# Addressing of pair-indexed operands in the edge loops: one-hot build, source add, head scoring, source weighting and the PE segment sums

A Trainium2 kernel in raw Bass, reviewed for correctness before it was run.

## The reference

~~~python
import numpy as np
import jax
import jax.numpy as jnp
def _softmax(x, axis=-1):
    return jax.nn.softmax(x, axis=axis)
def _gelu(x):
    return jax.nn.gelu(x, approximate=True)
def _silu(x):
    return jax.nn.silu(x)
def _sigmoid(x):
    return jax.nn.sigmoid(x)
def _layernorm(x, axis=-1, eps=1e-05):
    m = jnp.mean(x, axis=axis, keepdims=True)
    v = jnp.var(x, axis=axis, keepdims=True)
    return (x - m) / jnp.sqrt(v + eps)
def _scatter_add(tgt, idx, src, axis=0):
    return tgt.at[idx].add(src)
def _segment_sum(src, seg, n):
    return jax.ops.segment_sum(src, seg, n)
kernel_name = 'mk_gnn_ffn_d1_gnn_r8_f12121'
def setup_inputs(seed: int=0):
    np.random.seed(seed)
    _w = jnp.asarray
    def _rec_inputs():
        import jax
        import jax.numpy as jnp
        _gk = jax.random.key(seed)
        x = -0.0003019 + 1 * jax.random.normal(jax.random.fold_in(_gk, 1), (1250, 1024), jnp.float32)
        src = jax.random.randint(jax.random.fold_in(_gk, 2), (20000,), 0, 1250, jnp.int32)
        dst = jnp.minimum((1250 * jax.random.uniform(jax.random.fold_in(_gk, 3), (20000,)) ** 2.0).astype(jnp.int32), 9999)
        _o = jnp.argsort(dst, stable=True)
        src = src[_o]
        dst = dst[_o]
        return (x, src, dst)
    x, src, dst = _rec_inputs()
    def _L0_gnn_setup():
        import jax, jax.numpy as jnp
        import numpy as np
        N = 2500
        E = 40000
        IN = 1024
        HID = 256
        H = 4
        D = HID // H
        OUT = 1024
        EPS = 1e-06
        NEG_SLOPE = 0.2
        key = jax.random.key(seed)
        ks = jax.random.split(key, 8)
        x = jax.random.normal(ks[0], (N, IN), dtype=jnp.float32)
        edge_index = jax.random.randint(ks[1], (2, E), 0, N, dtype=jnp.int64)
        s = 0.02
        return {'x': x, 'edge_index': edge_index, 'rms_w': jnp.ones((IN,), dtype=jnp.float32), 'W_down': jax.random.normal(ks[2], (IN, HID), dtype=jnp.float32) * s, 'Wl': jax.random.normal(ks[3], (HID, HID), dtype=jnp.float32) * s, 'Wr': jax.random.normal(ks[4], (HID, HID), dtype=jnp.float32) * s, 'att': jax.random.normal(ks[5], (H, D), dtype=jnp.float32) * s, 'W_up': jax.random.normal(ks[6], (HID, OUT), dtype=jnp.float32) * s}
    _L0_gnn_all = _L0_gnn_setup()
    _L0_gnn_in = {k: v for k, v in _L0_gnn_all.items() if k in ('rms_w', 'W_down', 'Wl', 'Wr', 'att', 'W_up')}
    del _L0_gnn_all
    def _L0_ffn_setup():
        import jax, jax.numpy as jnp
        import numpy as np
        BLOCK = 16
        _GRID = jnp.array([0.0, 0.5, 1.0, 1.5, 2.0, 3.0, 4.0, 6.0], dtype=jnp.float32)
        _MID = jnp.array([0.25, 0.75, 1.25, 1.75, 2.5, 3.5, 5.0], dtype=jnp.float32)
        def fp4_quant_dequant(x):
            shape = x.shape
            xb = x.reshape(shape[:-1] + (shape[-1] // BLOCK, BLOCK))
            scale = jnp.max(jnp.abs(xb), axis=-1, keepdims=True) / 6.0
            scale = jnp.maximum(scale, jnp.float32(1e-12))
            xn = xb / scale
            idx = jnp.searchsorted(_MID, jnp.abs(xn))
            q = _GRID[idx] * jnp.sign(xn) * scale
            return q.reshape(shape)
        def fp4_linear(x, w):
            xq = fp4_quant_dequant(x)
            wq = fp4_quant_dequant(w)
            return jnp.einsum('bsk,nk->bsn', xq, wq)
        key = jax.random.key(seed)
        k1, k2, k3, k4 = jax.random.split(key, 4)
        H, I = (1024, 352)
        x = jax.random.normal(k1, (4, 512, H), dtype=jnp.float32)
        w_gate = jax.random.normal(k2, (I, H), dtype=jnp.float32) * 0.02
        w_up = jax.random.normal(k3, (I, H), dtype=jnp.float32) * 0.02
        w_down = jax.random.normal(k4, (H, I), dtype=jnp.float32) * 0.02
        return {'x': x, 'w_gate': w_gate, 'w_up': w_up, 'w_down': w_down}
    _L0_ffn_all = _L0_ffn_setup()
    _L0_ffn_in = {k: v for k, v in _L0_ffn_all.items() if k in ('w_gate', 'w_up', 'w_down')}
    del _L0_ffn_all
    return {'x': x, 'src': src, 'dst': dst, 'L0_gnn_rms_w': _L0_gnn_in['rms_w'], 'L0_gnn_W_down': _L0_gnn_in['W_down'], 'L0_gnn_Wl': _L0_gnn_in['Wl'], 'L0_gnn_Wr': _L0_gnn_in['Wr'], 'L0_gnn_att': _L0_gnn_in['att'], 'L0_gnn_W_up': _L0_gnn_in['W_up'], 'L0_ffn_w_gate': _L0_ffn_in['w_gate'], 'L0_ffn_w_up': _L0_ffn_in['w_up'], 'L0_ffn_w_down': _L0_ffn_in['w_down']}
def reference(x, src, dst, L0_gnn_rms_w, L0_gnn_W_down, L0_gnn_Wl, L0_gnn_Wr, L0_gnn_att, L0_gnn_W_up, L0_ffn_w_gate, L0_ffn_w_up, L0_ffn_w_down):
    import jax
    import jax.numpy as jnp
    def _L0_gnn_ref(x, edge_index, rms_w, W_down, Wl, Wr, att, W_up):
        import jax, jax.numpy as jnp
        import numpy as np
        N = 2500
        E = 40000
        IN = 1024
        HID = 256
        H = 4
        D = HID // H
        OUT = 1024
        EPS = 1e-06
        NEG_SLOPE = 0.2
        n = x.shape[0]
        ms = jnp.mean(jnp.square(x), axis=-1, keepdims=True)
        x = x * jax.lax.rsqrt(ms + EPS) * rms_w
        x = x @ W_down
        loop = jnp.arange(n, dtype=edge_index.dtype)
        src = jnp.concatenate([edge_index[0], loop])
        dst = jnp.concatenate([edge_index[1], loop])
        xl = (x @ Wl).reshape(n, H, D)
        xr = (x @ Wr).reshape(n, H, D)
        msg = xl[src] + xr[dst]
        act = jnp.where(msg > 0, msg, NEG_SLOPE * msg)
        e = jnp.einsum('ehd,hd->eh', act, att)
        m = jax.ops.segment_max(e, dst, num_segments=n)
        p = jnp.exp(e - m[dst])
        denom = jax.ops.segment_sum(p, dst, num_segments=n)
        alpha = p / (denom[dst] + 1e-16)
        out = jax.ops.segment_sum(alpha[..., None] * xl[src], dst, num_segments=n)
        out = out.reshape(n, HID)
        return out @ W_up
    def _L0_ffn_ref(x, w_gate, w_up, w_down):
        import jax, jax.numpy as jnp
        import numpy as np
        BLOCK = 16
        _GRID = jnp.array([0.0, 0.5, 1.0, 1.5, 2.0, 3.0, 4.0, 6.0], dtype=jnp.float32)
        _MID = jnp.array([0.25, 0.75, 1.25, 1.75, 2.5, 3.5, 5.0], dtype=jnp.float32)
        def fp4_quant_dequant(x):
            shape = x.shape
            xb = x.reshape(shape[:-1] + (shape[-1] // BLOCK, BLOCK))
            scale = jnp.max(jnp.abs(xb), axis=-1, keepdims=True) / 6.0
            scale = jnp.maximum(scale, jnp.float32(1e-12))
            xn = xb / scale
            idx = jnp.searchsorted(_MID, jnp.abs(xn))
            q = _GRID[idx] * jnp.sign(xn) * scale
            return q.reshape(shape)
        def fp4_linear(x, w):
            xq = fp4_quant_dequant(x)
            wq = fp4_quant_dequant(w)
            return jnp.einsum('bsk,nk->bsn', xq, wq)
        gate = fp4_linear(x, w_gate)
        y = fp4_linear(x, w_up)
        h = jax.nn.silu(gate) * y
        return fp4_linear(h, w_down)
    edge_index = jnp.stack([src, dst])
    x = x + _L0_gnn_ref(_layernorm(x, axis=-1), edge_index, L0_gnn_rms_w, L0_gnn_W_down, L0_gnn_Wl, L0_gnn_Wr, L0_gnn_att, L0_gnn_W_up)
    x = x + _L0_ffn_ref(_layernorm(x, axis=-1)[None], L0_ffn_w_gate, L0_ffn_w_up, L0_ffn_w_down)[0]
    return x
_drawn_inputs = setup_inputs
def setup_inputs(seed=0):
    import zlib
    import numpy as np
    out = dict(_drawn_inputs(seed))
    spreads = {'L0_gnn_rms_w': (1.0, 0.6)}
    factors = {'L0_gnn_Wr': 52.599, 'L0_gnn_att': 36.602}
    for name, (base, spread) in spreads.items():
        noise = np.random.default_rng([zlib.crc32(name.encode()), seed]).standard_normal(out[name].shape)
        drawn = base * np.exp(spread * noise) if base else spread * noise
        out[name] = jnp.asarray(drawn.astype(out[name].dtype))
    for name, factor in factors.items():
        out[name] = (out[name] * factor).astype(out[name].dtype)
    return out
~~~

## The kernel before

This version passed the check below.

Parts that the change does not touch are left out, as marked.

~~~python
from contextlib import ExitStack
import concourse.bass as bass
from concourse import mybir
N, IN, HID, H, D = 1250, 1024, 256, 4, 64
E, INTER, FP4 = 20000, 352, 16
P = 128
NB = 10
BN = N // NB
TILES = -(-E // P)
STEPS = TILES + NB - 1
PAIRS = STEPS // 2
PADDED = STEPS + 4
FOURS = -(-STEPS // 4)
KC = IN // P
CH = 2 * BN
CHUNKS = N // CH
W2 = 2 * HID
D1 = D + 1
ROW = H * D1
GU = 2 * INTER
NQ = IN // FP4
NQH = INTER // FP4
EXT = 2 * H + 1
EXT_AT = 16
WORD = 4
BIG = 1e30
FAR = 5000.0
RING = 4
UP_BANKS = ((3, 4), (1, 2))
DOWN_BANKS = (0, 3)
SPLIT = 112
QCOLS = (P, P, INTER - 2 * P)
MAGIC = 1.5 * 2.0 ** 22
class Chain:
    def __init__(self, engine, semaphore):
        self.engine, self.semaphore, self.base, self.k = engine, semaphore, 0, 0
    def link(self, instruction):
        instruction.then_inc(self.semaphore, 1)
        self.k += 1
        self.engine.wait_ge(self.semaphore, self.base + self.k)
    def enter(self, index, each):
        self.before, self.each = self.base + self.k, each
# ... lines 43 to 46 left out
def gnn_ffn(nc, x, xT, src, dst, rms, w_down, w_lr, att, w_up, f_gu, f_down, out, xl_table, gu_table, dn_table):
    fp32, i32 = mybir.dt.float32, mybir.dt.int32
    ALU, ACT, AX = mybir.AluOpType, mybir.ActivationFunctionType, mybir.AxisListType
    ctx = ExitStack()
    with ctx:
        def sb(name, shape, dt=fp32):
            return ctx.enter_context(nc.sbuf_tensor(name, shape, dt))
        def sem(name):
            return ctx.enter_context(nc.semaphore(name))
        arena = sb("arena", [P, STEPS * ROW])
        gathered = arena[:, :].rearrange("p (s f) -> p s f", f=ROW)
        class Cursor:
            def __init__(self, at=0):
                self.at = at
            def take(self, *shape, parts=P):
# ... lines 62 to 87 left out
        QUANTISER_AT = STEPS * ROW - 6 * IN - KC * P
# ... lines 89 to 102 left out
        BACK_STEPS = -(-c1.at // ROW)
# ... lines 104 to 154 left out
        psum = ctx.enter_context(nc.psum_tensor("psum", [P, 8, 512], fp32))
# ... lines 156 to 205 left out
        q_exact_in, q_exact = sem("q_exact_in"), sem("q_exact")
        gathered_in = [sem(f"gathered_in{r}") for r in range(RING)]
        dve_weighed = sem("dve_weighed")
        onehot_ready, onehotT_ready, onehotT_copied, xr_ready, msg_added, act_ready, att_done = (
            sem(n) for n in ("onehot_ready", "onehotT_ready", "onehotT_copied", "xr_ready", "msg_added",
                             "act_ready", "att_done"))
        pairs_ready, pairs_copied, ends_ready, ends_turned, runs_ready, runs_turned, max_ready, max_turned = (
            sem(n) for n in ("pairs_ready", "pairs_copied", "ends_ready", "ends_turned",
                             "runs_ready", "runs_turned", "max_ready", "max_turned"))
        shifted, exp_in, exp_done, weighted_ready, step_summed = (
            sem(n) for n in ("shifted", "exp_in", "exp_done", "weighted_ready", "step_summed"))
        zeros_done = sem("zeros_done")
        wu_in, weights_back, x_back = sem("wu_in"), sem("weights_back"), sem("x_back")
        attended_ready, attended_turned, attended_copied, up_ready, x1_ready = (
            sem(n) for n in ("attended_ready", "attended_turned", "attended_copied", "up_ready", "x1_ready"))
        f_var_ready, f_power_ready, norm_in, normed, x_rounding_in, x_exact, xq_ready, xq_turned, xq_copied = (
            sem(n) for n in ("f_var_ready", "f_power_ready", "norm_in", "normed", "x_rounding_in", "x_exact", "xq_ready",
                             "xq_turned", "xq_copied"))
        gu_ready, gate_read, gu_used, h_rounding_in, h_exact, hq_ready, hq_turned, hq_copied = (
            sem(n) for n in ("gu_ready", "gate_read", "gu_used", "h_rounding_in", "h_exact", "hq_ready", "hq_turned",
                             "hq_copied"))
        down_ready, out_ready, out_stored = sem("down_ready"), sem("out_ready"), sem("out_stored")
        def in_bytes(view):
            return view.bitcast(mybir.dt.uint8)
        def row_at(base, offset, size):
            return in_bytes(base)[:, bass.ds(offset, size * WORD)].bitcast(fp32)
        sums_all = psum[0:BN, 0:5, :].rearrange("p a b -> p (a b)")
        rel_all, score_all, ext_all = rel[:, :], score[:, :, :].rearrange("p s h -> p (s h)"), xr_all[:, 0:STEPS * EXT]
        def group_rows(first, g):
            return row_at(arena[:, :], steps_before(first, 2 * ROW, g), 2 * ROW)
        def steps_before(first, words, g):
            if isinstance(first, int):
                return (first + g) * words * WORD
            counter, groups = first
            return counter * (groups * words * WORD) + g * words * WORD
        def per_head(slot):
            return msg[:, slot, :].rearrange("p (a e) -> p a e", e=D1)
        block = ctx.enter_context(nc.Block())
        FP4_TILES = 6
        DN_TILES = 4
        EARLY_TILES = 3
        def gu_rows(t):
            return P if t < 5 else GU - 5 * P
        WQ_STORES = FP4_TILES + 2 * DN_TILES
        def load_weights(sp, t):
            if t < FP4_TILES:
                n = gu_rows(t)
                sp.dma_start(q_in[0:n, t % 2, :], f_gu[t * P:t * P + n, :]).then_inc(wq_in[t % 2], 16)
            else:
                sp.dma_start(q_in[:, t % 2, 0:2 * INTER].rearrange("p (j i) -> p j i", j=2),
                             f_down.rearrange("(t j p) i -> t p j i", j=2, p=P)[t - FP4_TILES]).then_inc(wq_in[t % 2], 16)
        def store_quantised(sp, t, gu_t):
            sp.wait_ge(wq_copied, 2 * (t + 1))
            if t < FP4_TILES:
                n = gu_rows(t)
                sp.dma_start(gu_t[:, :, t * P:t * P + n], q_turned[:, :, 0:n]).then_inc(wq_stored, 16)
            else:
                at = (t - FP4_TILES) * 2 * P
                sp.dma_start(dn_table[0:2 * P, at:at + 2 * P].rearrange("(c p) n -> p c n", p=P),
                             q_turned[:, 0:4, :].rearrange("p (c j) n -> p c (j n)", c=2)).then_inc(wq_stored, 16)
                sp.dma_start(dn_table[2 * P:INTER, at:at + 2 * P],
                             q_turned[0:QCOLS[2], 4:6, :].rearrange("p j n -> p (j n)")).then_inc(wq_stored, 16)
        @block.sync
        def _(sp):
# ... lines 270 to 309 left out
            with sp.Fori(0, NB) as b:
                sp.wait_ge(out_ready, b + 1)
                one = x1[:, bass.ds(b, 1), :].rearrange("p a f -> p (a f)")
                sp.dma_start(out[bass.ds(b * BN, SPLIT), :], one[0:SPLIT]).then_inc(out_stored, 16)
                sp.dma_start(out[bass.ds(b * BN + SPLIT, BN - SPLIT), :], one[SPLIT:BN]).then_inc(out_stored, 16)
            sp.wait_ge(out_stored, 32 * NB)
        @block.gpsimd
        def _(pool):
            nc.gpsimd.iota(count_i[:, :], pattern=[[1, STEPS]], base=0, channel_multiplier=0).then_inc(iotas_done, 1)
            nc.gpsimd.iota(part_i[:, :], pattern=[[P, 2]], base=0, channel_multiplier=1).then_inc(iotas_done, 1)
            nc.gpsimd.iota(slide_i[:, :], pattern=[[1, P + 3]], base=-1, channel_multiplier=-1).then_inc(iotas_done, 1)
            pool.wait_ge(var_ready, 2)
            nc.gpsimd.tensor_tensor(r_y[:, :], r_a[:, :], r_half[:, :], ALU.pow).then_inc(power_ready, 1)
# ... lines 323 to 325 left out
            for s in range(STEPS):
                if s == QUANTISER_AT // ROW:
                    pool.wait_ge(wq_stored, 16 * WQ_STORES)
                if s >= RING:
                    pool.wait_ge(gathered_in[s % RING], 16 * (s // RING))
                nc.gpsimd.indirect_dma_start(
                    out=gathered[:, s, :], out_offset=None, in_=xl_table[:, :],
                    in_offset=bass.IndirectOffsetOnAxis(ap=idx[:, s:s + 1], axis=0),
                ).then_inc(gathered_in[s % RING], 16)
            pool.wait_ge(f_var_ready, 1)
            nc.gpsimd.tensor_tensor(r_y[:, :], r_a[:, :], r_half[:, :], ALU.pow).then_inc(f_power_ready, 1)
        @block.scalar
        def _(act):
# ... lines 339 to 341 left out
            def turned_out(t):
                for half in range(2):
                    act.wait_ge(wq_turned, 2 * t + half + 1)
                    if t and half == 0:
                        act.wait_ge(wq_stored, 16 * (t if t <= FP4_TILES else FP4_TILES + 2 * (t - FP4_TILES)))
                    if t < FP4_TILES:
                        n = gu_rows(t)
# ... lines 349 to 358 left out
            act.wait_ge(c_ready, 1)
            nc.scalar.activation(cT, bank[4][:, 0:2].unsqueeze(2).broadcast_to([P, 2, BN]), ACT.Copy).then_inc(c_copied, 1)
            act.wait_ge(cw_ready, 1)
            nc.scalar.activation(cW, bank[5][0:BN, :], ACT.Copy).then_inc(cw_copied, 1)
# ... lines 363 to 378 left out
            def leaky(g, slot):
                act.wait_ge(msg_added, g + 1)
                m = per_head(slot)[:, :, 0:D]
                nc.scalar.activation(m, m, ACT.Relu, scale=0.8).then_inc(act_ready, 1)
            act.wait_ge(onehotT_ready, 1)
            onehots_out(0, 0)
            act.wait_ge(onehotT_ready, 2)
            onehots_out(1, 1)
            leaky(0, 0)
            act.wait_ge(onehotT_ready, 3)
            act.wait_ge(xr_ready, 1)
            onehots_out(2, 0)
            leaky(1, 1)
            with act.Fori(0, (PAIRS - 3) // 2) as i:
                for u in range(2):
                    g, slot = 2 * i + 2 + u, u
                    act.wait_ge(onehotT_ready, g + 2)
                    act.wait_ge(xr_ready, g)
                    onehots_out(g + 1, 1 - slot)
                    leaky(g, slot)
# ... lines 399 to 406 left out
            act.wait_ge(exp_in, 1)
            nc.scalar.activation(extras[:, :, 0:H], score[:, :, :], ACT.Exp).then_inc(exp_done, 1)
            nc.scalar.activation(extras[:, :, H:2 * H], extras[:, :, H:2 * H], ACT.Exp, scale=-1.0).then_inc(exp_done, 1)
            def attended_out(b, slot):
                act.wait_ge(attended_turned, b + 1)
# ... lines 412 to 421 left out
            def normalise(b):
                nc.scalar.activation(f_y, x1[:, bass.ds(b, 1), :].rearrange("p a f -> p (a f)"), ACT.Identity,
                                     bias=shift[:, bass.ds(b, 1)], scale=r_y[:, bass.ds(b, 1)]).then_inc(normed, 1)
            def below_x(b):
                act.wait_ge(x_rounding_in, b + 1)
# ... lines 427 to 475 left out
        def _(dve):
# ... lines 477 to 486 left out
            link(nc.vector.tensor_copy(slide[:, :], slide_i[:, :]))
            nc.vector.tensor_scalar(slide[:, :], slide[:, :], 0.0, None, ALU.is_equal).then_inc(idents_done, 1)
            dve.wait_ge(idents_done, 1)
            dve.wait_ge(edges_in, 16 * 6)
# ... lines 491 to 503 left out
            for g in range(2):
                nc.vector.tensor_scalar(chosen[:, g, :], tile_no, part_no[:, g:g + 1], None,
                                        ALU.is_equal).then_inc(chosen_ready, 1)
            dve.wait_ge(chosen_ready, 2)
            link(nc.vector.tensor_tensor(seg[:, :], count_row[:, :], tile_no, ALU.subtract))
# ... lines 509 to 545 left out
            Q_LINKS = 8
# ... lines 547 to 561 left out
            nc.vector.tensor_scalar(r_a[:, :], mean_var[:, :, 1], 1.0 + 1e-6, 1e-11, ALU.mult, ALU.add).then_inc(var_ready, 1)
            nc.vector.tensor_scalar(neg_mean[:, :], mean_var[:, :, 0], -1.0, None, ALU.mult).then_inc(var_ready, 1)
            dve.wait_ge(power_ready, 1)
            link(nc.vector.tensor_tensor(r_t[:, :], r_y[:, :], r_y[:, :], ALU.mult))
# ... lines 566 to 570 left out
            with dve.Fori(0, CHUNKS) as c:
                own.enter(c, 10)
                for u in range(2):
                    block_u = bass.ds(2 * c + u, 1)
                    def heads_of(rows):
                        return rows[:, block_u, :].rearrange("p a (h e) -> p (a h) e", e=D1)[:, :, 0:D]
                    dve.wait_ge(lr_ready, 2 * c + u + 1)
                    nc.vector.scalar_tensor_tensor(centred, cW, neg_mean[:, block_u], bank[2 + u][0:BN, :], ALU.mult,
                                                   ALU.add).then_inc(centred_ready, 1)
                    dve.wait_ge(centred_ready, 2 * c + u + 3)
                    link(nc.vector.tensor_scalar(heads_of(xl_sb), centred[:, 0:HID].rearrange("p (h d) -> p h d", h=H),
                                                 r_y[:, block_u], None, ALU.mult))
                    link(nc.vector.tensor_scalar(heads_of(xr_sb), centred[:, HID:W2].rearrange("p (h d) -> p h d", h=H),
                                                 r_y[:, block_u], None, ALU.mult))
                two = bass.ds(2 * c, 2)
                xl_two = xl_sb[:, two, :].rearrange("p u (h e) -> p (u h) e", e=D1)
                xr_two = xr_sb[:, two, :].rearrange("p u (h e) -> p (u h) e", e=D1)
                att_two = att_row[0:BN, :].rearrange("p (h d) -> p h d", h=H).unsqueeze(1).broadcast_to([BN, 2, H, D])
                def split(a):
                    return a.rearrange("p (u h) d -> p u h d", u=2)
                link(nc.vector.scalar_tensor_tensor(split(weighed_l), split(xl_two[:, :, 0:D]), 0.2, att_two, ALU.mult, ALU.mult))
                link(nc.vector.tensor_reduce(xl_two[:, :, D], weighed_l, AX.X, ALU.add))
                link(nc.vector.tensor_tensor(self_sum, xl_two[:, :, 0:D], xr_two[:, :, 0:D], ALU.add))
                link(nc.vector.tensor_scalar(self_sum, self_sum, 0.8, 0.0, ALU.mult, ALU.max))
                link(nc.vector.tensor_tensor(split(self_sum), split(self_sum), att_two, ALU.mult))
                link(nc.vector.tensor_reduce(self_pos, self_sum, AX.X, ALU.add))
                nc.vector.scalar_tensor_tensor(xr_two[:, :, D], self_pos, -1.0, xl_two[:, :, D], ALU.mult,
                                               ALU.subtract).then_inc(rows_done, 1)
                dve.wait_ge(rows_done, c + 1)
            own.leave(CHUNKS)
            quantise_tiles(range(EARLY_TILES, FP4_TILES + DN_TILES))
            def onehots(g, slot):
                for u in range(2):
                    done = nc.vector.tensor_scalar(onehot[:, slot, u, :], count_row[:, 0:BN],
                                                   rel[:, bass.ds(2 * g + u, 1)], None, ALU.is_equal)
                done.then_inc(onehot_ready, 1)
            def add_source(g, slot, turn):
                dve.wait_ge(xr_ready, g + 1)
                for u in range(2):
                    dve.wait_ge(gathered_in[(2 * slot + u) % RING], turn)
                nc.vector.tensor_tensor(msg[:, slot, :].rearrange("p (u f) -> p u f", u=2),
                                        psum[:, 2 + 2 * slot:4 + 2 * slot, 0:ROW],
                                        gathered[:, bass.ds(2 * g, 2), :], ALU.add).then_inc(msg_added, 1)
            def weigh(g, slot):
                dve.wait_ge(act_ready, g + 1)
                m = per_head(slot)[:, :, 0:D].rearrange("p (u h) d -> p u h d", u=2)
                nc.vector.tensor_tensor(m, m, att_row[:, :].rearrange("p (h d) -> p h d", h=H).unsqueeze(1).broadcast_to(
                    [P, 2, H, D]), ALU.mult).then_inc(dve_weighed, 1)
                dve.wait_ge(dve_weighed, g + 1)
                nc.vector.tensor_reduce(score[:, bass.ds(2 * g, 2), :].rearrange("p u h -> p (u h)"), per_head(slot), AX.X,
                                        ALU.add).then_inc(att_done, 1)
            onehots(0, 0)
            onehots(1, 1)
            add_source(0, 0, 16)
            dve.wait_ge(onehotT_ready, 1)
            onehots(2, 0)
            add_source(1, 1, 16)
            dve.wait_ge(onehotT_ready, 2)
            onehots(3, 1)
            weigh(0, 0)
            with dve.Fori(0, (PAIRS - 3) // 2) as i:
                for u in range(2):
                    g, slot = 2 * i + 2 + u, u
                    dve.wait_ge(att_done, g - 1)
                    add_source(g, slot, 16 * (i + 2))
                    dve.wait_ge(onehotT_ready, g + 1)
                    onehots(g + 2, slot)
                    weigh(g - 1, 1 - slot)
            dve.wait_ge(att_done, PAIRS - 2)
            add_source(PAIRS - 1, 0, 16 * ((PAIRS + 1) // 2))
            weigh(PAIRS - 2, 1)
            weigh(PAIRS - 1, 0)
            dve.wait_ge(pairs_copied, 3)
            link(nc.vector.tensor_tensor(same_l[:, 1:], seg_pair[:, 1:], seg_pair[:, 0:255], ALU.is_equal))
            nc.vector.tensor_copy(carry[:, 0:1], seg_pair[:, 0:1])
            nc.vector.tensor_copy(carry[:, 1:2], seg_pair[:, 255:256]).then_inc(ends_ready, 1)
            dve.wait_ge(ends_turned, 1)
            link(nc.vector.tensor_copy(carry[:, 2:4], bank[3][0:PAIRS, 0:2]))
            link(nc.vector.tensor_tensor(same_l[:, 0:1], carry[:, 0:1], carry[:, 2:3], ALU.is_equal))
            link(nc.vector.tensor_copy(same_r[:, 0:255], same_l[:, 1:]))
            link(nc.vector.tensor_tensor(same_r[:, 255:256], carry[:, 1:2], carry[:, 3:4], ALU.is_equal))
            link(nc.vector.tensor_scalar(seg_last[:, :], same_r, -1.0, 1.0, ALU.mult, ALU.add))
            link(nc.vector.tensor_scalar(gate_l, same_l.unsqueeze(1).broadcast_to([PAIRS, H, 256]), -1.0, BIG, ALU.add, ALU.mult))
            link(nc.vector.tensor_scalar(gate_r, same_r.unsqueeze(1).broadcast_to([PAIRS, H, 256]), -1.0, BIG, ALU.add, ALU.mult))
            link(nc.vector.tensor_copy(carry[:, 4:5], gate_l[:, 0, 0:1]))
            link(nc.vector.tensor_copy(carry[:, 5:6], gate_r[:, 0, 255:256]))
            link(nc.vector.memset(gate_l[:, :, 0:1], -BIG))
            link(nc.vector.memset(gate_r[:, :, 255:256], -BIG))
            link(nc.vector.tensor_tensor(carry[:, 6:7], carry[:, 0:1], carry[:, 1:2], ALU.is_equal))
            link(nc.vector.tensor_scalar(carry[:, 6:7], carry[:, 6:7], -1.0, BIG, ALU.add, ALU.mult))
            link(nc.vector.tensor_tensor(carry[:, 7:8], carry[:, 6:7], carry[:, 4:5], ALU.min))
            link(nc.vector.tensor_tensor(carry[:, 8:9], carry[:, 6:7], carry[:, 5:6], ALU.min))
            def flat(a):
                return a.rearrange("p h e -> p (h e)")
            link(nc.vector.tensor_tensor_scan(flat(m_fwd), flat(gate_l), flat(m_e), -BIG, ALU.add, ALU.max))
            nc.vector.tensor_tensor_scan(flat(m_bwd)[:, ::-1], flat(gate_r)[:, ::-1], flat(m_e)[:, ::-1], -BIG,
# ... lines 667 to 675 left out
            dve.wait_ge(runs_turned, 2)
            link(nc.vector.tensor_scalar(carry[:, 8:12], bank[5][0:PAIRS, 0:H], carry[:, 4:5], None, ALU.add))
            link(nc.vector.tensor_scalar(carry[:, 12:16], bank[5][0:PAIRS, H:2 * H], carry[:, 5:6], None, ALU.add))
            link(nc.vector.tensor_scalar(same_l, seg_pair, carry[:, 0:1], None, ALU.is_equal))
            link(nc.vector.tensor_scalar(same_l, same_l, -1.0, BIG, ALU.add, ALU.mult))
            link(nc.vector.tensor_scalar(same_r, seg_pair, carry[:, 1:2], None, ALU.is_equal))
            link(nc.vector.tensor_scalar(same_r, same_r, -1.0, BIG, ALU.add, ALU.mult))
            link(nc.vector.tensor_tensor(m_fwd, m_fwd, m_bwd, ALU.max))
            for h in range(H):
                link(nc.vector.scalar_tensor_tensor(m_fwd[:, h, :], same_l, carry[:, 8 + h:9 + h], m_fwd[:, h, :],
                                                    ALU.add, ALU.max))
                link(nc.vector.scalar_tensor_tensor(m_fwd[:, h, :], same_r, carry[:, 12 + h:13 + h], m_fwd[:, h, :],
                                                    ALU.add, ALU.max))
            nc.vector.tensor_scalar(m_fwd, m_fwd, 0.0, None, ALU.max).then_inc(max_ready, 1)
            dve.wait_ge(max_turned, 1)
            for n in range(2):
                for h in range(2):
                    link(nc.vector.tensor_copy(
                        extras[:, :, H + 2 * n + h].rearrange("p (q u) -> p u q", u=2),
                        bank[n][:, h * STEPS:(h + 1) * STEPS].rearrange("p (u q) -> p u q", u=2)))
            link(nc.vector.tensor_copy(extras[:, :, 2 * H].rearrange("p (q u) -> p u q", u=2),
                                       bank[2][:, 0:STEPS].rearrange("p (u q) -> p u q", u=2)))
            nc.vector.tensor_tensor(score[:, :, :], score[:, :, :], extras[:, :, H:2 * H], ALU.subtract).then_inc(exp_in, 1)
            dve.wait_ge(exp_done, 2)
            nc.vector.tensor_tensor(extras[:, :, H:2 * H], extras[:, :, H:2 * H],
                                    extras[:, :, 2 * H:EXT].broadcast_to([P, STEPS, H]), ALU.mult).then_inc(shifted, 1)
            def weigh_source(g, slot):
                for u in range(2):
                    nc.vector.tensor_scalar(wide_onehot[:, slot, u, :], count_row[:, 0:BN],
                                            rel[:, bass.ds(2 * g + u, 1)], None, ALU.is_equal)
                rows = gathered[:, bass.ds(2 * g, 2), :].rearrange("p u (h e) -> p u h e", h=H)[:, :, :, 0:D]
                nc.vector.tensor_tensor(
                    rows, rows, extras[:, bass.ds(2 * g, 2), 0:H].unsqueeze(3).broadcast_to([P, 2, H, D]),
                    ALU.mult).then_inc(weighted_ready, 1)
            dve.wait_ge(shifted, 1)
            nc.vector.memset(zeros[0:1, :], 0.0).then_inc(zeros_done, 1)
            for g in range(4):
                weigh_source(g, g)
            with dve.Fori(0, PAIRS // 4 - 1) as i:
                for u in range(4):
                    dve.wait_ge(step_summed, 4 * i + u + 1)
                    weigh_source(4 * i + 4 + u, u)
            for g in range(PAIRS - PAIRS % 4, PAIRS):
                dve.wait_ge(step_summed, g - 3)
                weigh_source(g, g % 4)
            dve.wait_ge(step_summed, PAIRS)
            dve.wait_ge(xl_in, 32)
            sums = bank[5][0:BN, 0:NB * EXT_AT].rearrange("p (b e) -> p b e", e=EXT_AT)[:, :, 0:EXT]
            link(nc.vector.tensor_copy(node_ext[:, :, :], sums))
            own_p = self_rest
            link(nc.vector.tensor_tensor(own_p[:, :, :], node_ext[:, :, H:2 * H],
                                         node_ext[:, :, 2 * H:EXT].broadcast_to([BN, NB, H]), ALU.subtract))
            link(nc.vector.tensor_scalar(own_p[:, :, :], own_p[:, :, :], 1.0, None, ALU.add))
            link(nc.vector.tensor_tensor(self_score[:, :, :], node_ext[:, :, 0:H], own_p[:, :, :], ALU.add))
            link(nc.vector.tensor_scalar(self_score[:, :, :], self_score[:, :, :], 1e-16, None, ALU.add))
            link(nc.vector.reciprocal(self_score[:, :, :], self_score[:, :, :]))
            link(nc.vector.tensor_tensor(merged.rearrange("p b (h d) -> p b h d", h=H),
                                         xl_back[:, :, :].rearrange("p b (h e) -> p b h e", h=H)[:, :, :, 0:D],
                                         own_p[:, :, :].unsqueeze(3).broadcast_to([BN, NB, H, D]),
                                         ALU.mult))
            for n in range(NB // 2):
                done = nc.vector.tensor_tensor(merged[:, 2 * n:2 * n + 2, :], merged[:, 2 * n:2 * n + 2, :],
                                               bank[n][0:BN, :].rearrange("p (b f) -> p b f", b=2), ALU.add)
            link(done)
            def attend(b, slot):
                nc.vector.tensor_tensor(attended[:, slot, :].rearrange("p (h d) -> p h d", h=H),
                                        merged[:, bass.ds(b, 1), :].rearrange("p a (h d) -> p (a h) d", h=H),
                                        self_score[:, bass.ds(b, 1), :].rearrange("p a h -> p (a h)").unsqueeze(2).broadcast_to([BN, H, D]),
                                        ALU.mult).then_inc(attended_ready, 1)
            def first_residual(b, slot):
                one = bass.ds(b, 1)
                for half in range(2):
                    dve.wait_ge(up_ready, 2 * b + half + 1)
# ... lines 749 to 769 left out
            first_residual(NB - 1, 1)
            nc.vector.tensor_scalar(r_a[:, :], mean_var[:, :, 1], 1e-5, None, ALU.add).then_inc(f_var_ready, 1)
            dve.wait_ge(f_power_ready, 1)
            link(nc.vector.tensor_tensor(r_t[:, :], r_y[:, :], r_y[:, :], ALU.mult))
# ... lines 774 to 794 left out
            def second_residual(b):
                for half in range(2):
                    dve.wait_ge(down_ready, 2 * b + half + 1)
                    row = x1[:, bass.ds(b, 1), half * 512:half * 512 + 512].rearrange("p a f -> p (a f)")
                    done = nc.vector.tensor_tensor(row, row, bank[DOWN_BANKS[half]][0:BN, :], ALU.add)
                done.then_inc(out_ready, 1)
            quantise_x(0)
            quantise_x(1)
# ... lines 803 to 814 left out
        def _(pe):
# ... lines 816 to 819 left out
            mm(bank[7][:, 0:STEPS], ones[:, :], passed[:, 0, :], start=True, stop=False)
            mm(bank[7][:, 0:STEPS], ones[0:TILES - P, :], passed[0:TILES - P, 1, :], start=False, stop=True).then_inc(tile_no_ready, 1)
            pe.wait_ge(chosen_ready, 2)
            for t in range(2):
# ... lines 824 to 875 left out
            def turn_onehots(g, slot):
                pe.wait_ge(onehot_ready, g + 1)
                for u in range(2):
                    last = nc.tensor.transpose(bank[slot][0:BN, u * P:(u + 1) * P], onehot[:, slot, u, :], ident)
                last.then_inc(onehotT_ready, 1)
            def target_rows(g, slot, blocks):
                pe.wait_ge(onehotT_copied, g + 1)
                for u in range(2):
                    last = mm(bank[2 + 2 * slot + u][:, 0:ROW], onehotT[:, slot, u, :],
                              xr_all[0:BN, bass.ds(blocks[u] * ROW, ROW)], start=True, stop=True)
                last.then_inc(xr_ready, 1)
            def word_of(n):
                return nc.values_load(four_blocks[0:1, bass.ds(n, 1)], engines=[pe.engine], min_val=0, max_val=0x9999,
                                      skip_runtime_bounds_check_because="every digit is the number of a block")
            def block_times(word, j, bits):
                shift = 4 * j - bits
                moved = word >> shift if shift > 0 else word << -shift if shift < 0 else word
# ... lines 893 to 905 left out
            with pe.Fori(0, (PAIRS - 3) // 2) as i:
                blocks = blocks_of(i + 1)
                for u in range(2):
                    g, slot = 2 * i + 2 + u, u
                    pe.wait_ge(onehotT_copied, g)
                    turn_onehots(g + 1, 1 - slot)
                    pe.wait_ge(msg_added, g - 1)
                    target_rows(g, slot, blocks[2 * u:2 * u + 2])
            pe.wait_ge(msg_added, PAIRS - 2)
            target_rows(PAIRS - 1, 0, blocks_of(FOURS - 1)[0:2])
            pe.wait_ge(att_done, PAIRS)
            pairs = score[:, :, :].rearrange("p (q u) h -> p u h q", u=2)
            for n in range(2):
                for h in range(2):
# ... lines 920 to 927 left out
            pe.wait_ge(ends_ready, 1)
            mm(bank[3][0:PAIRS, 0:1], slide[0:PAIRS, 0:PAIRS], carry[:, 1:2], start=True, stop=True)
            mm(bank[3][0:PAIRS, 1:2], slide[0:PAIRS, 2:PAIRS + 2], carry[:, 0:1], start=True, stop=True).then_inc(ends_turned, 1)
            pe.wait_ge(runs_ready, 1)
            small = ident[0:PAIRS, 0:PAIRS]
            for a, what in enumerate((m_fwd[:, :, 255], m_bwd[:, :, 0], carry[:, 7:8].broadcast_to([PAIRS, H]),
                                      carry[:, 8:9].broadcast_to([PAIRS, H]))):
                last = nc.tensor.transpose(bank[4][0:H, a * PAIRS:(a + 1) * PAIRS], what, small)
            last.then_inc(runs_turned, 1)
            pe.wait_ge(runs_ready, 2)
            nc.tensor.transpose(bank[5][0:PAIRS, 0:H], run_l[:, 0:PAIRS], ident[0:H, 0:H])
            nc.tensor.transpose(bank[5][0:PAIRS, H:2 * H], run_r[:, 1:PAIRS + 1], ident[0:H, 0:H]).then_inc(runs_turned, 1)
            pe.wait_ge(max_ready, 1)
            for n in range(2):
                for h in range(2):
                    for u in range(2):
                        nc.tensor.transpose(bank[n][:, h * STEPS + u * PAIRS:h * STEPS + (u + 1) * PAIRS],
                                            m_fwd[:, 2 * n + h, u * P:(u + 1) * P], small)
            for u in range(2):
                last = nc.tensor.transpose(bank[2][:, u * PAIRS:(u + 1) * PAIRS], seg_last[:, u * P:(u + 1) * P], small)
            last.then_inc(max_turned, 1)
            pe.wait_ge(zeros_done, 1)
            for n in range(6):
                mm(bank[n][:, :], zeros[0:1, 0:P], zeros[0:1, :], start=True, stop=True)
            def sum_step(first, g, slot, word):
                pe.wait_ge(weighted_ready, (first if isinstance(first, int) else first[0] * first[1]) + g + 1)
                for u in range(2):
                    sums_at = block_times(word, 2 * (g % 2) + u, 8)
                    rows = row_at(arena[:, :], steps_before(first, 2 * ROW, g) + u * ROW * WORD, ROW)
                    mm(sums_all[:, bass.ds(sums_at, HID)], wide_onehot[:, slot, u, :],
                       rows.rearrange("p (h e) -> p h e", e=D1)[:, :, 0:D], start=False, stop=True, skip_group_check=True)
                    last = mm(bank[5][0:BN, bass.ds(sums_at >> 4, EXT)], wide_onehot[:, slot, u, :],
                              row_at(ext_all, steps_before(first, 2 * EXT, g) + u * EXT * WORD, EXT),
                              start=False, stop=True, skip_group_check=True)
                last.then_inc(step_summed, 1)
            with pe.Fori(0, PAIRS // 4) as i:
                words = word_of(2 * i), word_of(2 * i + 1)
                for u in range(4):
                    sum_step((i, 4), u, u, words[u // 2])
            first = PAIRS - PAIRS % 4
            words = word_of(FOURS - 2), word_of(FOURS - 1)
            for u in range(3):
                sum_step(first, u, u, words[u // 2])
            def turn_attended(b, slot):
                pe.wait_ge(attended_ready, b + 1)
                for c in range(2):
                    last = nc.tensor.transpose(bank[(0, 7)[slot]][:, c * BN:(c + 1) * BN],
                                               attended[:, slot, c * P:(c + 1) * P],
                                               ident[0:BN, 0:BN])
                last.then_inc(attended_turned, 1)
            def project_up(b, slot):
                pe.wait_ge(attended_copied, b + 1)
                if not isinstance(b, int):
                    pe.wait_ge(x1_ready, 2 * b - 2)
                for half in range(2):
                    for c in range(2):
                        last = mm(bank[UP_BANKS[slot][half]][0:BN, :], attendedT[:, slot, c, :],
                                  wu_sb[:, c, half * 512:half * 512 + 512], start=(c == 0), stop=(c == 1))
                    last.then_inc(up_ready, 1)
            pe.wait_ge(wu_in, 16)
            turn_attended(0, 0)
# ... lines 989 to 1010 left out
            def gate_up(b):
                pe.wait_ge(xq_copied, 2 * b + 2)
                if not isinstance(b, int) or b:
                    pe.wait_ge(gu_used, b)
                for k in range(KC):
# ... lines 1016 to 1050 left out
def kernel(x, src, dst, L0_gnn_rms_w, L0_gnn_W_down, L0_gnn_Wl, L0_gnn_Wr, L0_gnn_att, L0_gnn_W_up,
# ... lines 1052 to 1071 left out
    args = [nc.dram_tensor(name, a.shape, mybir.dt.from_np(a.dtype), kind="ExternalInput").ap()
            for name, a in arrays.items()]
    fp32 = mybir.dt.float32
    out = nc.dram_tensor("out", (N, IN), fp32, kind="ExternalOutput").ap()
    xl_table = nc.dram_tensor("xl_table", (N, ROW), fp32, kind="Internal").ap()
    gu_table = nc.dram_tensor("gu_table", (IN, GU), fp32, kind="Internal").ap()
    dn_table = nc.dram_tensor("dn_table", (INTER, IN), fp32, kind="Internal").ap()
# ... lines 1079 to 1082 left out
~~~

## The change

The edge loops on the vector engine now address each pair of steps through byte-offset views, with the loop counter times one constant plus a build-time constant, in place of indices built from a derived pair number. Helpers take the counter `i` (or `None` outside a loop) and a literal pair `g`, from which slots and semaphore targets follow. The two one-hot comparisons of a pair become a single `tensor_tensor` over a broadcast of `rel`. This should cut register arithmetic and vector instruction count while leaving the schedule as it was.

~~~diff
--- before.py
+++ after.py
@@ -230,15 +230,10 @@
         def row_at(base, offset, size):
             return in_bytes(base)[:, bass.ds(offset, size * WORD)].bitcast(fp32)
         sums_all = psum[0:BN, 0:5, :].rearrange("p a b -> p (a b)")
         rel_all, score_all, ext_all = rel[:, :], score[:, :, :].rearrange("p s h -> p (s h)"), xr_all[:, 0:STEPS * EXT]
-        def group_rows(first, g):
-            return row_at(arena[:, :], steps_before(first, 2 * ROW, g), 2 * ROW)
-        def steps_before(first, words, g):
-            if isinstance(first, int):
-                return (first + g) * words * WORD
-            counter, groups = first
-            return counter * (groups * words * WORD) + g * words * WORD
+        def group_at(base, i, g, words):
+            return row_at(base, g * words * WORD if i is None else i * (2 * words * WORD) + g * words * WORD, words)
         def per_head(slot):
             return msg[:, slot, :].rearrange("p (a e) -> p a e", e=D1)
         block = ctx.enter_context(nc.Block())
         FP4_TILES = 6
@@ -598,49 +593,49 @@
                                                ALU.subtract).then_inc(rows_done, 1)
                 dve.wait_ge(rows_done, c + 1)
             own.leave(CHUNKS)
             quantise_tiles(range(EARLY_TILES, FP4_TILES + DN_TILES))
-            def onehots(g, slot):
+            def onehots(i, g):
+                nc.vector.tensor_tensor(onehot[:, g % 2, :, :], count_row[:, 0:BN].unsqueeze(1).broadcast_to([P, 2, BN]),
+                                        group_at(rel_all, i, g, 2).unsqueeze(2).broadcast_to([P, 2, BN]),
+                                        ALU.is_equal).then_inc(onehot_ready, 1)
+            def add_source(i, g):
+                slot, before = g % 2, 0 if i is None else 2 * i
                 for u in range(2):
-                    done = nc.vector.tensor_scalar(onehot[:, slot, u, :], count_row[:, 0:BN],
-                                                   rel[:, bass.ds(2 * g + u, 1)], None, ALU.is_equal)
-                done.then_inc(onehot_ready, 1)
-            def add_source(g, slot, turn):
-                dve.wait_ge(xr_ready, g + 1)
-                for u in range(2):
-                    dve.wait_ge(gathered_in[(2 * slot + u) % RING], turn)
+                    dve.wait_ge(gathered_in[(2 * slot + u) % RING], 16 * (g // 2 + 1) if i is None else 16 * i + 16 * (g // 2 + 1))
+                dve.wait_ge(xr_ready, before + g + 1)
                 nc.vector.tensor_tensor(msg[:, slot, :].rearrange("p (u f) -> p u f", u=2),
                                         psum[:, 2 + 2 * slot:4 + 2 * slot, 0:ROW],
-                                        gathered[:, bass.ds(2 * g, 2), :], ALU.add).then_inc(msg_added, 1)
-            def weigh(g, slot):
-                dve.wait_ge(act_ready, g + 1)
+                                        group_at(arena[:, :], i, g, 2 * ROW).rearrange("p (u f) -> p u f", u=2),
+                                        ALU.add).then_inc(msg_added, 1)
+            def weigh(i, g):
+                slot, before = g % 2, 0 if i is None else 2 * i
+                dve.wait_ge(act_ready, before + g + 1)
                 m = per_head(slot)[:, :, 0:D].rearrange("p (u h) d -> p u h d", u=2)
                 nc.vector.tensor_tensor(m, m, att_row[:, :].rearrange("p (h d) -> p h d", h=H).unsqueeze(1).broadcast_to(
                     [P, 2, H, D]), ALU.mult).then_inc(dve_weighed, 1)
-                dve.wait_ge(dve_weighed, g + 1)
-                nc.vector.tensor_reduce(score[:, bass.ds(2 * g, 2), :].rearrange("p u h -> p (u h)"), per_head(slot), AX.X,
-                                        ALU.add).then_inc(att_done, 1)
-            onehots(0, 0)
-            onehots(1, 1)
-            add_source(0, 0, 16)
+                dve.wait_ge(dve_weighed, before + g + 1)
+                nc.vector.tensor_reduce(group_at(score_all, i, g, 2 * H), per_head(slot), AX.X, ALU.add).then_inc(att_done, 1)
+            onehots(None, 0)
+            onehots(None, 1)
+            add_source(None, 0)
             dve.wait_ge(onehotT_ready, 1)
-            onehots(2, 0)
-            add_source(1, 1, 16)
+            onehots(None, 2)
+            add_source(None, 1)
             dve.wait_ge(onehotT_ready, 2)
-            onehots(3, 1)
-            weigh(0, 0)
+            onehots(None, 3)
+            weigh(None, 0)
             with dve.Fori(0, (PAIRS - 3) // 2) as i:
-                for u in range(2):
-                    g, slot = 2 * i + 2 + u, u
-                    dve.wait_ge(att_done, g - 1)
-                    add_source(g, slot, 16 * (i + 2))
-                    dve.wait_ge(onehotT_ready, g + 1)
-                    onehots(g + 2, slot)
-                    weigh(g - 1, 1 - slot)
+                for g in (2, 3):
+                    dve.wait_ge(att_done, 2 * i + g - 1)
+                    add_source(i, g)
+                    dve.wait_ge(onehotT_ready, 2 * i + g + 1)
+                    onehots(i, g + 2)
+                    weigh(i, g - 1)
             dve.wait_ge(att_done, PAIRS - 2)
-            add_source(PAIRS - 1, 0, 16 * ((PAIRS + 1) // 2))
-            weigh(PAIRS - 2, 1)
-            weigh(PAIRS - 1, 0)
+            add_source(None, PAIRS - 1)
+            weigh(None, PAIRS - 2)
+            weigh(None, PAIRS - 1)
             dve.wait_ge(pairs_copied, 3)
             link(nc.vector.tensor_tensor(same_l[:, 1:], seg_pair[:, 1:], seg_pair[:, 0:255], ALU.is_equal))
             nc.vector.tensor_copy(carry[:, 0:1], seg_pair[:, 0:1])
             nc.vector.tensor_copy(carry[:, 1:2], seg_pair[:, 255:256]).then_inc(ends_ready, 1)
@@ -698,27 +693,33 @@
             nc.vector.tensor_tensor(score[:, :, :], score[:, :, :], extras[:, :, H:2 * H], ALU.subtract).then_inc(exp_in, 1)
             dve.wait_ge(exp_done, 2)
             nc.vector.tensor_tensor(extras[:, :, H:2 * H], extras[:, :, H:2 * H],
                                     extras[:, :, 2 * H:EXT].broadcast_to([P, STEPS, H]), ALU.mult).then_inc(shifted, 1)
-            def weigh_source(g, slot):
+            def weigh_source(i, g, slot):
                 for u in range(2):
+                    rel_at = g * 2 * WORD + u * WORD
                     nc.vector.tensor_scalar(wide_onehot[:, slot, u, :], count_row[:, 0:BN],
-                                            rel[:, bass.ds(2 * g + u, 1)], None, ALU.is_equal)
-                rows = gathered[:, bass.ds(2 * g, 2), :].rearrange("p u (h e) -> p u h e", h=H)[:, :, :, 0:D]
+                                            row_at(rel_all, rel_at if i is None else i * (8 * WORD) + rel_at, 1),
+                                            None, ALU.is_equal)
+                def part(base, words):
+                    at = g * 2 * words * WORD
+                    return row_at(base, at if i is None else i * (8 * words * WORD) + at, 2 * words)
+                rows = part(arena[:, :], ROW).rearrange("p (u h e) -> p u h e", u=2, h=H)[:, :, :, 0:D]
                 nc.vector.tensor_tensor(
-                    rows, rows, extras[:, bass.ds(2 * g, 2), 0:H].unsqueeze(3).broadcast_to([P, 2, H, D]),
+                    rows, rows,
+                    part(ext_all, EXT).rearrange("p (u e) -> p u e", u=2)[:, :, 0:H].unsqueeze(3).broadcast_to([P, 2, H, D]),
                     ALU.mult).then_inc(weighted_ready, 1)
             dve.wait_ge(shifted, 1)
             nc.vector.memset(zeros[0:1, :], 0.0).then_inc(zeros_done, 1)
             for g in range(4):
-                weigh_source(g, g)
+                weigh_source(None, g, g)
             with dve.Fori(0, PAIRS // 4 - 1) as i:
                 for u in range(4):
                     dve.wait_ge(step_summed, 4 * i + u + 1)
-                    weigh_source(4 * i + 4 + u, u)
+                    weigh_source(i, 4 + u, u)
             for g in range(PAIRS - PAIRS % 4, PAIRS):
                 dve.wait_ge(step_summed, g - 3)
-                weigh_source(g, g % 4)
+                weigh_source(None, g, g % 4)
             dve.wait_ge(step_summed, PAIRS)
             dve.wait_ge(xl_in, 32)
             sums = bank[5][0:BN, 0:NB * EXT_AT].rearrange("p (b e) -> p b e", e=EXT_AT)[:, :, 0:EXT]
             link(nc.vector.tensor_copy(node_ext[:, :, :], sums))
@@ -948,27 +949,28 @@
             last.then_inc(max_turned, 1)
             pe.wait_ge(zeros_done, 1)
             for n in range(6):
                 mm(bank[n][:, :], zeros[0:1, 0:P], zeros[0:1, :], start=True, stop=True)
-            def sum_step(first, g, slot, word):
-                pe.wait_ge(weighted_ready, (first if isinstance(first, int) else first[0] * first[1]) + g + 1)
+            def sum_step(i, g, slot, word):
+                pe.wait_ge(weighted_ready, g + 1 if i is None else 4 * i + g + 1)
                 for u in range(2):
-                    sums_at = block_times(word, 2 * (g % 2) + u, 8)
-                    rows = row_at(arena[:, :], steps_before(first, 2 * ROW, g) + u * ROW * WORD, ROW)
+                    def part(base, words):
+                        at = (2 * g + u) * words * WORD
+                        return row_at(base, at if i is None else i * (8 * words * WORD) + at, words)
+                    sums_at = block_times(word, 2 * (slot % 2) + u, 8)
                     mm(sums_all[:, bass.ds(sums_at, HID)], wide_onehot[:, slot, u, :],
-                       rows.rearrange("p (h e) -> p h e", e=D1)[:, :, 0:D], start=False, stop=True, skip_group_check=True)
-                    last = mm(bank[5][0:BN, bass.ds(sums_at >> 4, EXT)], wide_onehot[:, slot, u, :],
-                              row_at(ext_all, steps_before(first, 2 * EXT, g) + u * EXT * WORD, EXT),
+                       part(arena[:, :], ROW).rearrange("p (h e) -> p h e", e=D1)[:, :, 0:D], start=False, stop=True,
+                       skip_group_check=True)
+                    last = mm(bank[5][0:BN, bass.ds(sums_at >> 4, EXT)], wide_onehot[:, slot, u, :], part(ext_all, EXT),
                               start=False, stop=True, skip_group_check=True)
                 last.then_inc(step_summed, 1)
             with pe.Fori(0, PAIRS // 4) as i:
                 words = word_of(2 * i), word_of(2 * i + 1)
                 for u in range(4):
-                    sum_step((i, 4), u, u, words[u // 2])
-            first = PAIRS - PAIRS % 4
+                    sum_step(i, u, u, words[u // 2])
             words = word_of(FOURS - 2), word_of(FOURS - 1)
-            for u in range(3):
-                sum_step(first, u, u, words[u // 2])
+            for u in range(PAIRS % 4):
+                sum_step(None, PAIRS - PAIRS % 4 + u, u, words[u // 2])
             def turn_attended(b, slot):
                 pe.wait_ge(attended_ready, b + 1)
                 for c in range(2):
                     last = nc.tensor.transpose(bank[(0, 7)[slot]][:, c * BN:(c + 1) * BN],
~~~

## The check

The check is the build for the chip, then a run in the instruction-level simulator with its race detector on. The run must end, and the outputs must be finite and agree with the reference within bounds. The ways it can end:

A. it passes
B. a data race: two accesses to the same memory (SBUF, PSUM or DRAM) that nothing orders, a PSUM bank conflict among them
C. a semaphore race: a wait that different increments can meet, or an increment or clear that is not ordered with a wait and can change what the wait sees
D. deadlock or hang: instructions wait on each other for ever, whether the build finds the cycle, the simulator stops, or the run times out
E. NaN or inf turns up in an output or on the way
F. wrong values: finite, but they differ from the reference by more than the check allows
G. a read of memory that was never written or still holds another tile's data, or an access out of bounds
H. the build refuses the kernel: no space, an operand or instruction that the hardware rules do not allow, or a check of the builder such as low-precision accumulation
I. the chip stops the program with an error

## The review, before the run

Constants: TILES = 157, STEPS = 166, PAIRS = 83, FOURS = 42, ROW = 260, EXT = 9. The scoring loop runs 40 trips, the weighting loop 19 and the summing loop 20.

**Addresses in the scoring loop.** `group_at` gives `i * (2 * words * WORD) + g * words * WORD`, which is pair 2i+g.
- `add_source(i, g)` with g in (2, 3) covers pairs 2 to 81, and 82 follows outside the loop.
- `weigh(i, g - 1)` covers 1 to 80, with 0 before the loop and 81 and 82 after it.
- `onehots(i, g + 2)` covers 4 to 83. Pair 83 reads `rel` columns 166 and 167, as the old `rel[:, bass.ds(2 * g + u, 1)]` did, so bounds and written state are unchanged.

**Slots.** `g % 2` gives 0, 1 for the add, 0, 1 for the one-hots and 1, 0 for the weighing. These equal the old `slot`, `slot` and `1 - slot`. The call for pair 82 uses slot 0, as before.

**Semaphores, vector engine.**
- `onehot_ready` still rises once per pair, 84 times in all. The increment sits on the only writer, so PE's `onehot_ready >= g + 1` covers both halves.
- Rewriting a one-hot slot is held by `dve.wait_ge(onehotT_ready, 2 * i + g + 1)`, the old value.
- The gather wait in the loop is `16 * i + 16 * (g // 2 + 1)` = 16(i+2), the old value. For pair 82 it is 16·42 = 672, equal to the old 16·((83+1)//2).
- Gather waits now precede the `xr_ready` wait. The gathers depend on `wq_stored` and on earlier gathers, never on this loop, so the swap closes no cycle. The pool waits before reusing each of the four semaphores, so only one transfer is in flight per semaphore.
- `act_ready` and `dve_weighed` use `before + g + 1`, the global pair plus one. The mult-to-reduce dependency on the same engine still has its wait.
- `att_done >= 2i+g-1` still guards reuse of `msg`.

**PSUM.** `add_source` reads banks 2 to 5 behind `xr_ready`. PE rewrites them behind `msg_added`, which is unchanged.

**Weighting.** Loop offsets are `i * 8 * words` words plus 2·g·words, so pair 4i+g with g = 4 to 7 covers 4 to 79. Pairs 0 to 3 and 80 to 82 are static. The slot is passed explicitly. Reuse of `wide_onehot` waits on `step_summed >= 4i+u+1`, as before. `(u h e)` splits 520 words into 2·4·65, and `(u e)` splits 18 into 2·9. PE already reads the extras through `ext_all`, so the layout agrees.

**Summing.** The offset is (2g+u)·words plus 8i·words, which is step 2(4i+g)+u. The wait is 4i+g+1. The tail has PAIRS % 4 = 3 pairs, 80 to 82, with waits 81 to 83. Its words 40 and 41 match steps 160 to 165. Block digits now come from `slot % 2`, which equals the old `g % 2` because the old code passed `u` for both. `part` closes over `u` but is called within the same trip.

**Operands of the new one-hot.** The output is [P, 2, BN], and `count_row` and `rel` are broadcast to that shape. Both inputs were used from partition 0, so the different-quadrant vector hazard in the Trainium skill's VectorE page does not arise. `is_equal` already appears in a `tensor_tensor` (`same_l`). Comparing the same values gives exact 0 and 1.

**Least trust.** `row_at(rel_all, ...)` and `group_at(score_all, ...)` reinterpret `rel` and `score` as bytes and back to fp32, so both must be fp32 with contiguous rows. Their allocation is not shown, but fp32 is the default of `sb`. `arena` and `ext_all` already go through `row_at` with register offsets. The removed `group_rows` and `steps_before` could be called in an unshown line, but the visible callers are all converted.

Chances: A 91%, B 2%, C 1%, D 1%, E 0.5%, F 1.5%, G 1%, H 1.5%, I 0.5%.

Forecast: A

## The result

The version passed the check.

## Why

The change rewrites addresses and wait targets and replaces the two one-hot instructions of a pair in the scoring loop with one; `weigh_source` keeps its two. It holds because each address and target comes out at its old number, and each increment still follows the last write it announces.

**Step of the counter.** The scoring loop takes two pairs a trip, so `group_at` uses `i * (2 * words * WORD)` for a group of `words` words. On the last trip, i = 39, `onehots(i, g + 2)` with g = 3 reaches pair 78 + 5 = 83, which is `rel` columns 166 and 167. The old `rel[:, bass.ds(2 * g + u, 1)]` read the same two.

The weighting and summing loops take four pairs a trip, and there `words` is one step, so the factor is `i * (8 * words * WORD)`. In the arena that is 8320 bytes a trip. On the last weighting trip, i = 18 and g = 7, the rows start at 149760 + 14560 = 164320 and end at 166400, the end of pair 79. The static tail starts there. A factor of 4 would have put trip 1 on pairs 6 to 9 and weighted some rows twice.

**Semaphore targets.** A literal `g` no longer counts the pairs of earlier trips, so each wait must add them. `slot, before = g % 2, 0 if i is None else 2 * i` does this for `xr_ready`, `act_ready` and `dve_weighed`. Without it a wait on a later trip would already be met, and the add could read PSUM before the matmuls of `target_rows` wrote it.

The gather wait `16 * i + 16 * (g // 2 + 1)` gives 32 on trip 0 and 656 on trip 39; pair 82 waits for 672. Steps 164 and 165 are the 42nd gathers on their semaphores, and 42 × 16 = 672. The pool's `pool.wait_ge(gathered_in[s % RING], 16 * (s // RING))` keeps one gather in flight per semaphore, so no later transfer can fill the count.

**Order of the two waits in `add_source`.** On the vector engine no instruction stands between the gather waits and `dve.wait_ge(xr_ready, before + g + 1)`, and the printed lines only raise these semaphores. The add starts only when all are met, whichever comes first.

**Slots and increments.** `g % 2` picks the old slot, because a trip advances by two pairs. The merged one-hot writes both halves of its slot, and its own increment covers them. There are 84 increments, and PE needs 83. Overwriting a slot still waits on `onehotT_ready`; the last wait, for 82, means pair 81 has been turned before pair 83's one-hot lands on it.

**Tail of the sum.** `sum_step(None, PAIRS - PAIRS % 4 + u, u, words[u // 2])` covers pairs 80 to 82 and waits for 81 to 83. The digit comes from `slot % 2`, the same as the old `g % 2` with g = u.

**Not settled.** The one run shows that the result agrees and that no race was found. It does not isolate any one of these expressions; variants with a slip in them were not run. The declarations of `rel` and `score` are in lines left out, so that they are contiguous fp32 is inferred from the pass and from the default of `sb`. Whether the kernel became faster is not shown.

## On a chip

The pass leaves open whether the register-held start addresses of the loop operands, which the old `bass.ds` indices had too and which are now formed from byte offsets, behave the same on a chip: the SBUF page of the Trainium skill says that neither the ISA assert nor the compiler back end checks the alignment of such an address. In the code every added offset is a multiple of `WORD`, so alignment rests on the tensors' base addresses, which are not shown; speed on a chip was not run.

## The review in hindsight

The forecast was right. The deciding step was to turn every `(i, g)` back into a global pair or step number and compare it with the old expression: "pair 4i+g with g = 4 to 7 covers 4 to 79", and "For pair 82 it is 16·42 = 672". The review did this for addresses, slots and wait targets alike.

One argument was weaker than the code allowed. For the swapped waits the review said "The gathers depend on `wq_stored` and on earlier gathers, never on this loop", which leans on pool code that is partly left out. It was enough that no instruction stands between the waits and that the printed lines only raise these semaphores, so their order cannot change what must hold before the add.

The doubt about `rel` and `score` being read as bytes was placed well and given a small weight, and the run bore that out.

## What to carry to other kernels

When a derived index is replaced by counter times constant plus literal, write out the first and last trip of each loop for addresses, slots and semaphore targets alike, and compare them with the old numbers and with the static head and tail. Check the factor against the groups per trip and the width of one group, since loops that advance by two and by four pairs need different ones. When two adjacent `wait_ge` waits on one engine are swapped, check that no instruction lies between them and that nothing lowers or clears either semaphore meanwhile; then both orders ask for the same conditions before the next instruction.
